# Rescheduling the attention divide, the output projection and the routing steps between attention units

A Trainium2 kernel in raw Bass, reviewed for correctness before it was run.

## The reference

~~~python
import numpy as np
import jax
import jax.numpy as jnp
def _softmax(x, axis=-1):
    return jax.nn.softmax(x, axis=axis)
def _gelu(x):
    return jax.nn.gelu(x, approximate=True)
def _silu(x):
    return jax.nn.silu(x)
def _sigmoid(x):
    return jax.nn.sigmoid(x)
def _layernorm(x, axis=-1, eps=1e-05):
    m = jnp.mean(x, axis=axis, keepdims=True)
    v = jnp.var(x, axis=axis, keepdims=True)
    return (x - m) / jnp.sqrt(v + eps)
def _scatter_add(tgt, idx, src, axis=0):
    return tgt.at[idx].add(src)
def _segment_sum(src, seg, n):
    return jax.ops.segment_sum(src, seg, n)
kernel_name = 'mk_seq_postln_d1_jaxref_r8_093476'
def setup_inputs(seed: int=0):
    np.random.seed(seed)
    _w = jnp.asarray
    def _L0_attn_setup():
        import jax, jax.numpy as jnp
        import numpy as np
        HIDDEN = 256
        HEADS = 16
        HEAD_DIM = HIDDEN // HEADS
        NEG = -10000000000.0
        key = jax.random.key(seed)
        k1, k2, k3 = jax.random.split(key, 3)
        x = jax.random.normal(k1, (2, 256, HIDDEN), dtype=jnp.float32)
        w_qkv = jax.random.normal(k2, (HIDDEN, 3 * HIDDEN), dtype=jnp.float32) / np.sqrt(HIDDEN)
        w_out = jax.random.normal(k3, (HIDDEN, HIDDEN), dtype=jnp.float32) / np.sqrt(HIDDEN)
        return {'x': x, 'w_qkv': w_qkv, 'w_out': w_out}
    _L0_attn_in = _L0_attn_setup()
    def _L0_ffn_setup():
        import jax, jax.numpy as jnp
        import numpy as np
        NUM_EXPERTS = 32
        TOP_K = 4
        HIDDEN = 256
        INTER = 96
        key = jax.random.key(seed)
        k1, k2, k3, k4 = jax.random.split(key, 4)
        hidden_states = jax.random.normal(k1, (4, 64, HIDDEN), dtype=jnp.float32)
        gate = jax.random.normal(k2, (HIDDEN, NUM_EXPERTS), dtype=jnp.float32) * 0.02
        gate_up_proj = jax.random.normal(k3, (NUM_EXPERTS, HIDDEN, 2 * INTER), dtype=jnp.float32) * 0.02
        down_proj = jax.random.normal(k4, (NUM_EXPERTS, INTER, HIDDEN), dtype=jnp.float32) * 0.02
        return {'hidden_states': hidden_states, 'gate': gate, 'gate_up_proj': gate_up_proj, 'down_proj': down_proj}
    _L0_ffn_in = _L0_ffn_setup()
    _d = {'L0_attn_x': _L0_attn_in['x'], 'L0_attn_w_qkv': _L0_attn_in['w_qkv'], 'L0_attn_w_out': _L0_attn_in['w_out'], 'L0_ffn_gate': _L0_ffn_in['gate'], 'L0_ffn_gate_up_proj': _L0_ffn_in['gate_up_proj'], 'L0_ffn_down_proj': _L0_ffn_in['down_proj']}
    _x0 = _d['L0_attn_x']
    _d['L0_attn_x'] = jax.random.normal(jax.random.fold_in(jax.random.key(seed), 1), (4, 512, 256), dtype=_x0.dtype)
    del _x0
    return _d
def reference(L0_attn_x, L0_attn_w_qkv, L0_attn_w_out, L0_ffn_gate, L0_ffn_gate_up_proj, L0_ffn_down_proj):
    def _L0_attn_ref(x, w_qkv, w_out):
        import jax, jax.numpy as jnp
        import numpy as np
        HIDDEN = 256
        HEADS = 16
        HEAD_DIM = HIDDEN // HEADS
        NEG = -10000000000.0
        b, s, _ = x.shape
        qkv = x @ w_qkv
        qkv = qkv.reshape(b, s, 3, HEADS, HEAD_DIM)
        q, k, v = (qkv[:, :, 0], qkv[:, :, 1], qkv[:, :, 2])
        scale = jnp.sqrt(jnp.float32(HEAD_DIM)).astype(x.dtype)
        q = q / scale
        scores = jnp.einsum('bqhd,bkhd->bhqk', q, k)
        causal_mask = jnp.arange(s)[:, None] >= jnp.arange(s)[None, :]
        scores = jnp.where(causal_mask[None, None], scores, NEG)
        attn = jax.nn.softmax(scores, axis=-1)
        out = jnp.einsum('bhqk,bkhd->bqhd', attn, v).reshape(b, s, HIDDEN)
        return out @ w_out
    def _L0_ffn_ref(hidden_states, gate, gate_up_proj, down_proj):
        import jax, jax.numpy as jnp
        import numpy as np
        NUM_EXPERTS = 32
        TOP_K = 4
        HIDDEN = 256
        INTER = 96
        batch_size = hidden_states.shape[0]
        x = hidden_states.reshape(-1, HIDDEN)
        num_tokens = x.shape[0]
        router_logits = jnp.einsum('TD,DE->TE', x, gate)
        routing_weights = jax.nn.softmax(router_logits.astype(jnp.float32), axis=-1)
        top_k_weights, top_k_indices = jax.lax.top_k(routing_weights, TOP_K)
        top_k_weights = top_k_weights / top_k_weights.sum(axis=-1, keepdims=True)
        top_k_weights = top_k_weights.astype(x.dtype)
        router_weights = jnp.zeros((num_tokens, NUM_EXPERTS), dtype=x.dtype)
        token_indices = jnp.broadcast_to(jnp.arange(num_tokens)[:, None], top_k_indices.shape)
        router_weights = router_weights.at[token_indices, top_k_indices].set(top_k_weights)
        gate_up = jnp.einsum('TD,EDF->TEF', x, gate_up_proj)
        g, u = jnp.split(gate_up, 2, axis=-1)
        gated = u * jax.nn.silu(g)
        next_states = jnp.einsum('TEF,EFD->TED', gated, down_proj)
        next_states = (next_states * router_weights[..., None]).sum(axis=1)
        return next_states.reshape(batch_size, -1, HIDDEN)
    x = L0_attn_x
    x = _layernorm(x + _L0_attn_ref(x, L0_attn_w_qkv, L0_attn_w_out), axis=-1)
    x = _layernorm(x + _L0_ffn_ref(x, L0_ffn_gate, L0_ffn_gate_up_proj, L0_ffn_down_proj), axis=-1)
    return x
_drawn_inputs = setup_inputs
def setup_inputs(seed=0):
    import zlib
    import numpy as np
    out = dict(_drawn_inputs(seed))
    spreads = {}
    factors = {'L0_ffn_gate': 8.0, 'L0_ffn_gate_up_proj': 8.0, 'L0_ffn_down_proj': 8.0}
    for name, (base, spread) in spreads.items():
        noise = np.random.default_rng([zlib.crc32(name.encode()), seed]).standard_normal(out[name].shape)
        drawn = base * np.exp(spread * noise) if base else spread * noise
        out[name] = jnp.asarray(drawn.astype(out[name].dtype))
    for name, factor in factors.items():
        out[name] = (out[name] * factor).astype(out[name].dtype)
    return out
~~~

## The kernel before

This version passed the check below.

~~~python
from contextlib import ExitStack
import concourse.bass as bass
from concourse import mybir
ALU = mybir.AluOpType
ACT = mybir.ActivationFunctionType
AX = mybir.AxisListType
F32 = mybir.dt.float32
BF16 = mybir.dt.bfloat16
I32 = mybir.dt.int32
B, S, D = 4, 512, 256
H, HD = 16, 16
NE, FF = 32, 96
NT = B * S // 128
EPS = 1e-5
RG = 3
LAG = 5
NPT = 2
TOPK = 4
TILES = B * S * TOPK // 128 + NE - 1
CAP = B * S + 128
ROW = D + 4
NXG = 14
NY = 6
PADDING = 1 << 20
LN_EXP_SET = 6
class Queue:
    def __init__(self, sem):
        self.sem = sem
        self.count = 0
        self.items = []
        self.seen = {}
    def wait(self, *tickets):
        for t in tickets:
            if t is None:
                continue
            sem, value = t
            if self.seen.get(id(sem), 0) < value:
                self.seen[id(sem)] = value
                self.items.append(lambda e, sem=sem, value=value: e.wait_ge(sem, value))
    def put(self, fn, *tickets):
        self.wait(*tickets)
        self.items.append(fn)
    def do(self, fn, *tickets):
        self.wait(*tickets)
        self.count += 1
        self.items.append(lambda e: fn(e).then_inc(self.sem, 1))
        return (self.sem, self.count)
    def dma(self, fn, lane, *tickets):
        self.wait(*tickets)
        lane.count += 16
        self.items.append(lambda e: fn(e).then_inc(lane.sem, 16))
        return (lane.sem, lane.count)
    def run(self, e):
        for item in self.items:
            item(e)
class Lane:
    def __init__(self, sem):
        self.sem = sem
        self.count = 0
def build(nc, x, w_qkv, w_out, gate, gup, dwn, out):
    ctx = ExitStack()
    with ctx:
        def sb(name, shape, dt):
            return ctx.enter_context(nc.sbuf_tensor(name, shape, dt))
        def sem(name):
            return ctx.enter_context(nc.semaphore(name))
        base = (nc.sbuf_base + 63) // 64 * 64
        region = 159 * 1024
        sb("region", [128, (region + 64) // 4], F32)
        place = [base]
        def at(name, shape, dt):
            n = 2 if dt == BF16 else 4
            for d in shape[1:]:
                n *= d
            t = nc.alloc_sbuf_tensor_at(name, shape, dt, offset=place[0])
            place[0] += (n + 63) // 64 * 64
            assert place[0] <= base + region, (name, place[0] - base)
            return t
        X = sb("X", [128, NT, D], F32)
        GT = sb("GT", [128, 2, NE], F32)
        MX = sb("MX", [128, 2, 8, 4], F32)
        NM = sb("NM", [32, 2, 2, 128], BF16)
        ST = sb("ST", [128, NT, 6], F32)
        MV = sb("MV", [128, NT, 2], F32)
        RS = sb("RS", [128, NT], F32)
        RZ = sb("RZ", [128, NT], F32)
        VE = sb("VE", [128, NT], F32)
        idf = sb("idf", [128, 128], F32)
        idb = sb("idb", [128, 128], BF16)
        mneg = sb("mneg", [128, 128], BF16)
        X1T = sb("X1T", [128, 2, S], F32)
        XP = sb("XP", [128, 2, TOPK, ROW], F32)
        LG = sb("LG", [128, 4, NE], F32)
        T8 = sb("T8", [128, 4, 8], F32)
        IX = sb("IX", [128, 4, 8], mybir.dt.uint32)
        IE = sb("IE", [128, 16], F32)
        OH = sb("OH", [128, 16, NE], F32)
        MB = sb("MB", [128, NT, NE], BF16)
        POS = sb("POS", [128, 4, NE], F32)
        BASE = sb("BASE", [128, 2, NE], F32)
        RF = sb("RF", [128, 16], F32)
        RI = sb("RI", [128, 2, 16], I32)
        EW = sb("EW", [128, 4, TOPK], F32)
        SW = sb("SW", [128, 4], F32)
        DS = sb("DS", [128, NT * TOPK], I32)
        iot = sb("iot", [128, NE], F32)
        jcol = sb("jcol", [128, 1], F32)
        ones = sb("ones", [128, 128], BF16)
        low = sb("low", [128, 128], BF16)
        ui = sb("ui", [NE, 2 * NE], BF16)
        onef = sb("onef", [128, NE], F32)
        pad = sb("pad", [128, ROW], F32)
        NC = sb("NC", [NE, 4], F32)
        NI = sb("NI", [NE, 2], I32)
        NB = sb("NB", [NE, 128], BF16)
        EN = sb("EN", [128, 2 * NE], F32)
        JK = sb("JK", [128, 2, NE], F32)
        TF = sb("TF", [128, 8], F32)
        TI = sb("TI", [128, 4], I32)
        FI = sb("FI", [1, NE], I32)
        DM = sb("DM", [1, 1], F32)
        GU = at("GU", [128, NE * 2 * 2 * FF], F32)
        DN = at("DN", [FF, NE * 4 * FF], F32)
        XG = at("XG", [128, NXG, ROW], F32)
        XGT = at("XGT", [128, 2, 2, 128], F32)
        SG = at("SG", [128, 2, FF], F32)
        HH = at("HH", [128, 2, FF], F32)
        HT = at("HT", [FF, 2, 128], F32)
        Y = at("Y", [128, NY, D], F32)
        place[0] = base + NE // 2 * 2 * 2 * FF * 4
        PT = at("PT", [128, NPT, 5, 512], F32)
        QS = at("QS", [128, RG, 8, S], BF16)
        KS = at("KS", [128, RG, 8, S], BF16)
        XT = at("XT", [128, 2, 2, S], F32)
        WQ = at("WQ", [128, 2, 3 * D], F32)
        PA = at("PA", [128, 2, 3, 512], BF16)
        RE = at("RE", [128, 2, 512], F32)
        V = at("V", [128, 2, 4, H // 2, 7 * HD], F32)
        AT = at("AT", [128, 2, 2, 512], F32)
        WO = at("WO", [128, 2, D], F32)
        RC = at("RC", [128, 512], F32)
        place[0] = base
        YL = at("YL", [128, NT // 2, 2, TOPK, D], F32)
        PS = ctx.enter_context(nc.psum_tensor("PS", [128, 8, 512], F32))
        SC = nc.dram_tensor("scratch_qk", [2, 3, 256, B * S], BF16)
        XS = nc.dram_tensor("scratch_slots", [NE * CAP + 128, ROW], F32)
        YK = nc.dram_tensor("scratch_y", [B * S * TOPK, D], F32)
        pe, act, dve, pool, sp = (Queue(sem(f"s_{n}")) for n in ("pe", "act", "dve", "pool", "sp"))
        lanes = {}
        def lane(name):
            if name not in lanes:
                lanes[name] = Lane(sem(f"l_{name}"))
            return lanes[name]
        z2 = pool.do(lambda e: e.memset(ones[:, :], 1.0))
        z0 = pool.do(lambda e: e.memset(idf[:, :], 1.0))
        t_idf = pool.do(lambda e: e.affine_select(out=idf[:, :], in_=idf[:, :], compare_op=ALU.is_equal, fill=0.0,
                                                  base=0, pattern=[[1, 128]], channel_multiplier=-1), z0)
        z1 = pool.do(lambda e: e.memset(mneg[:, :], 0.0))
        t_mneg = pool.do(lambda e: e.affine_select(out=mneg[:, :], in_=mneg[:, :], compare_op=ALU.is_ge, fill=-1e30,
                                                   base=0, pattern=[[-1, 128]], channel_multiplier=1), z1)
        t_idb = pool.do(lambda e: e.tensor_copy(idb[:, :], idf[:, :]), t_idf)
        act.put(lambda e: e.add_instruction(mybir.InstLoadActFuncSet(
            name=nc.get_next_instruction_name(), engine=mybir.EngineType.Activation, act_func_set_id=LN_EXP_SET,
            ins=[], outs=[])))
        xr = x.rearrange("b (t p) d -> p (b t) d", p=128)
        t_x = []
        for b in range(B):
            t_x.append(sp.dma(lambda e, b=b: e.dma_start(X[:, 4 * b:4 * b + 4, :], xr[:, 4 * b:4 * b + 4, :]), lane(f"x{b}")))
            if b == 0:
                t_wq = sp.dma(lambda e: e.dma_start(WQ[:, :, :], w_qkv.rearrange("(c p) n -> p c n", p=128)), lane("wq"))
        t_low = pool.do(lambda e: e.affine_select(out=low[:, :], in_=ones[:, :], compare_op=ALU.is_gt, fill=0.0,
                                                  base=0, pattern=[[1, 128]], channel_multiplier=-1), z2)
        z3 = pool.do(lambda e: e.affine_select(out=ui[:, 0:NE], in_=ones[0:NE, 0:NE], compare_op=ALU.is_ge, fill=0.0,
                                               base=0, pattern=[[1, NE]], channel_multiplier=-1), z2)
        t_ui = pool.do(lambda e: e.affine_select(out=ui[:, NE:2 * NE], in_=ones[0:NE, 0:NE], compare_op=ALU.is_equal,
                                                 fill=0.0, base=0, pattern=[[1, NE]], channel_multiplier=-1), z3)
        t_iot = pool.do(lambda e: e.iota(iot[:, :], pattern=[[1, NE]], base=0, channel_multiplier=0,
                                         allow_small_or_imprecise_dtypes=True))
        t_jcol = pool.do(lambda e: e.iota(jcol[:, :], pattern=[[0, 1]], base=0, channel_multiplier=1,
                                          allow_small_or_imprecise_dtypes=True))
        t_ds = pool.do(lambda e: e.iota(DS[:, :], pattern=[[128 * TOPK, NT], [1, TOPK]], base=0,
                                        channel_multiplier=TOPK))
        t_onef = pool.do(lambda e: e.memset(onef[:, :], 1.0))
        z4 = pool.do(lambda e: e.memset(pad[:, :], 0.0))
        t_pad = pool.do(lambda e: e.memset(pad[:, D + 1:D + 2].bitcast(I32), PADDING), z4)
        t_xp0 = pool.do(lambda e: e.memset(XP[:, :, :, D + 2:ROW], 0.0))
        t_base = {-1: dve.do(lambda e: e.tensor_scalar(BASE[:, 1, :], iot[:, :], float(CAP), None, ALU.mult), t_iot)}
        gu4 = GU[:, :].rearrange("p (x c n) -> p x c n", x=NE, c=2)
        def load_gu(a, b, name, *tickets):
            for c in range(2):
                t = sp.dma(lambda e, c=c: e.dma_start(
                    gu4[:, a:b, c, :], gup[a:b, 128 * c:128 * c + 128, :].rearrange("x p n -> p x n")),
                    lane(name), *tickets)
            return t
        for n in range(2):
            t_one = sp.dma(lambda e, n=n: e.dma_start(
                KS[96 + n:97 + n, :, :, :].rearrange("p r h (q c) -> p (r h q) c", c=128),
                ones[0:4 * 8 * RG, :]), lane("one"), z2)
        for o in (1, 2, 3, 5, 6):
            t_v1 = pool.do(lambda e, o=o: e.memset(V[:, :, :, :, HD * o:HD * o + HD], float(o in (2, 6))))
        misc = {"n": 0, 6: None, 7: None}
        def misc_bank():
            misc["n"] += 1
            return 6 + misc["n"] % 2
        flip = {"n": 0}
        def evac(o, i, *tickets, both=False):
            flip["n"] += 1
            if flip["n"] % 2:
                return act.do(lambda e: e.activation(o, i, ACT.Copy), *tickets)
            return dve.do(lambda e: e.tensor_copy(o, i), *tickets)
        t_xt = {}
        xt_free = {}
        def unit_xt(b, c):
            k = misc_bank()
            for q in range(4):
                t = pe.do(lambda e, q=q: e.transpose(PS[:, k, 128 * q:128 * q + 128],
                                                     X[:, 4 * b + q, 128 * c:128 * c + 128], idf[:, :]),
                          misc[k], t_idf, t_x[b])
            misc[k] = t_xt[b, c] = evac(XT[:, b % 2, c, :], PS[:, k, :], t, xt_free.get(b - 2))
        part = {"n": 0, "free": [None, None], "re": [None, None]}
        t_sc = {}
        def unit_qk(b, m):
            k = misc_bank()
            for c in range(2):
                t = pe.do(lambda e, c=c: e.matmul(PS[:, k, :], WQ[:, c, 128 * m:128 * m + 128],
                                                  XT[:, b % 2, c, :], start=(c == 0), stop=(c == 1)),
                          misc[k], t_wq, t_xt[b, c])
            r = part["n"] % 2
            part["n"] += 1
            sc = 0.25 if m < 2 else 1.0
            t1 = act.do(lambda e: e.activation(PA[:, r, 0, :], PS[:, k, :], ACT.Copy, scale=sc), t, part["free"][r])
            t2 = dve.do(lambda e: e.scalar_tensor_tensor(out=RE[:, r, :], in0=PS[:, k, :], scalar=sc,
                                                         in1=PA[:, r, 0, :], op0=ALU.mult, op1=ALU.subtract),
                        t1, part["re"][r])
            misc[k] = t2
            t3 = act.do(lambda e: e.activation(PA[:, r, 1, :], RE[:, r, :], ACT.Copy), t2, part["free"][r])
            t4 = pool.do(lambda e: e.tensor_tensor(PA[:, r, 2, :], RE[:, r, :], PA[:, r, 1, :], ALU.subtract), t3)
            part["re"][r] = t4
            rows = 128 * (m % 2)
            part["free"][r] = t_sc[b, m] = sp.dma(
                lambda e: e.dma_start(SC[m // 2, :, rows:rows + 128, S * b:S * b + S].rearrange("q f t -> f q t"),
                                      PA[:, r, :, :]), lane(f"sc{r}"), t1, t4)
        t_v = {}
        def unit_v(b, half):
            k = misc_bank()
            for q in range(2):
                tt = 4 * b + 2 * half + q
                for c in range(2):
                    t = pe.do(lambda e, q=q, c=c, tt=tt: e.matmul(
                        PS[:, k, 256 * q:256 * q + 256], XT[:, b % 2, c, 128 * (tt % 4):128 * (tt % 4) + 128],
                        WQ[:, c, 512:768], start=(c == 0), stop=(c == 1)), misc[k], t_wq, t_xt[b, c])
            xt_free[b] = t
            for o in range(2):
                t1 = act.do(lambda e, o=o: e.activation(
                    V[:, b % 2, 2 * half:2 * half + 2, :, 4 * HD * o:4 * HD * o + HD],
                    PS[:, k, :].rearrange("p (q m x d) -> p q m x d", q=2, x=2, d=HD)[:, :, :, o, :],
                    ACT.Copy), t, t_v1, pv_done.get(8 * (b - 1) - 1))
            misc[k] = t_v[b, half] = t1
        KPART = [0, 0, 0, 1, 1, 2]
        QPART = [0, 1, 2, 0, 1, 0]
        t_ld = {}
        st_done = {}
        mx_done = {}
        def load_group(g):
            b, half = g // 2, g % 2
            r = g % RG
            w = [st_done.get(g - RG)]
            for n, (dst, parts, m) in enumerate(((QS, QPART, half), (KS, KPART, 2 + half))):
                for s in range(6):
                    src = SC[n, parts[s], 128 * half:128 * half + 128, S * b:S * b + S]
                    t = sp.dma(lambda e, dst=dst, s=s, src=src: e.dma_start(
                        dst[16 * s:16 * s + 16, r, :, :], src.rearrange("(h d) t -> d h t", d=HD)),
                        lane(f"ld{r}"), t_sc[b, m], *w)
            t_ld[g] = t
        bank_mx = [None, None]
        mx_free = [None, None]
        nmx = {"n": 0}
        def max_unit(i, u):
            g, r = i // 4, (i // 4) % RG
            k = nmx["n"] % 2
            nmx["n"] += 1
            h0 = 2 * (i % 4)
            if u < 2:
                todo = [(h0 + u, 3, 0)]
            elif u < 4:
                todo = [(h0 + u - 2, 2, 0), (h0 + u - 2, 0, 384)]
            else:
                todo = [(h0, 1, 0), (h0 + 1, 1, 256)]
            for h, qt, at in todo:
                n = 128 * (qt + 1)
                pe.put(lambda e, h=h, qt=qt, at=at, n=n: e.matmul(
                    PS[:, k, at:at + n], QS[0:96, r, h, 128 * qt:128 * qt + 128], KS[0:96, r, h, 0:n],
                    start=True, stop=True), bank_mx[k], t_ld[g])
                t = pe.do(lambda e, at=at, n=n: e.matmul(
                    PS[:, k, at + n - 128:at + n], idb[:, :], mneg[:, :], start=False, stop=True,
                    skip_group_check=True), t_idb, t_mneg)
            w = (t, mx_free[g % 2])
            M = MX[:, g % 2, :, :]
            if u < 4:
                for h, qt, at in todo:
                    n = 128 * (qt + 1)
                    t = dve.do(lambda e, h=h, qt=qt, at=at, n=n: e.tensor_reduce(
                        M[:, h, qt:qt + 1], PS[:, k, at:at + n], AX.X, ALU.max), *w)
            else:
                t = dve.do(lambda e: e.tensor_reduce(
                    M[:, h0:h0 + 2, 1], PS[:, k, :].rearrange("p (h n) -> p h n", h=2), AX.X, ALU.max), *w)
            bank_mx[k] = mx_done[g] = t
        nm_free = [None, None]
        t_nm = {}
        def send_max(g):
            r = g % RG
            k = misc_bank()
            t = pe.do(lambda e: e.transpose(PS[0:32, k, 0:128], MX[:, g % 2, :, :].rearrange("p h q -> p (h q)"),
                                            idf[:, :]), misc[k], mx_done[g], t_idf)
            mx_free[g % 2] = t
            t1 = dve.do(lambda e: e.tensor_scalar(NM[:, g % 2, 0, :], PS[0:32, k, 0:128], -1.0, None, ALU.mult),
                        t, nm_free[g % 2])
            t2 = dve.do(lambda e: e.scalar_tensor_tensor(
                out=NM[:, g % 2, 1, :], in0=PS[0:32, k, 0:128], scalar=-1.0, in1=NM[:, g % 2, 0, :],
                op0=ALU.mult, op1=ALU.subtract), t1)
            misc[k] = t2
            for n in range(2):
                t = sp.dma(lambda e, n=n: e.dma_start(
                    QS[96 + n:97 + n, r, :, :].rearrange("p h (q c) -> p (h q) c", c=128),
                    NM[:, g % 2, n, :]), lane(f"nm{g % 2}"), t2, st_done.get(g - RG))
            nm_free[g % 2] = t_nm[g] = t
        bank_st = [None] * 2
        nst = {"n": 0}
        pv_done = {}
        t_p = {}
        def st_unit(p, u):
            g, r, h0 = p // 4, (p // 4) % RG, 2 * (p % 4)
            k = nst["n"] % 2
            nst["n"] += 1
            if u < 2:
                todo = [(h0 + u, 0, 0)]
            elif u < 4:
                todo = [(h0 + u - 2, 1, 0), (h0 + u - 2, 3, 384)]
            else:
                todo = [(h0, 2, 0), (h0 + 1, 2, 256)]
            for h, j, at in todo:
                n = 512 - 128 * j
                t = pe.do(lambda e, h=h, j=j, at=at, n=n: e.matmul(
                    PS[:, 2 + k, at:at + n], KS[0:98, r, h, 128 * j:128 * j + 128], QS[0:98, r, h, 128 * j:512],
                    start=True, stop=True), bank_st[k], t_ld[g], t_nm[g], t_one)
            if u == 4:
                st_done[g] = t
            o = PT[:, p % NPT, u, :]
            t = act.do(lambda e: e.activation(o, PS[:, 2 + k, :], ACT.Exp), t, pv_done.get(p - NPT))
            bank_st[k] = t
            d = o.rearrange("p (a c) -> p a c", c=128)
            d = d[:, 0:1, :] if u < 2 else (d[:, 0:4:3, :] if u < 4 else d[:, 0:4:2, :])
            t_p[p, u] = pool.do(lambda e: e.affine_select(
                out=d, in_=d, compare_op=ALU.is_ge, fill=0.0, base=0,
                pattern=[[0, 1 if u < 2 else 2], [1, 128]], channel_multiplier=-1), t)
        bank_pv = [(), ()]
        rc_free = [None]
        at_done = {}
        at_free = {}
        t_x1 = {}
        PV_SPLIT = [0, 2, 4, 6, 7, 8]
        def pv_unit(p, n):
            b, m = p // 8, p % 8
            todo = []
            for h in range(2):
                todo += [(h, 0, h, 0), (h, 1, 2 + h, 0), (h, 3, 2 + h, 384), (h, 2, 4, 256 * h)]
            todo.sort(key=lambda x: x[2])
            for i in range(PV_SPLIT[n], PV_SPLIT[n + 1]):
                h, j, u, at = todo[i]
                c = 512 - 128 * j
                t = pe.do(lambda e, i=i, h=h, j=j, u=u, at=at, c=c: e.matmul(
                    PS[0:64, 4 + p % 2, 128 * j:512], V[:, b % 2, j, m, 3 * HD * h:3 * HD * h + 4 * HD],
                    PT[:, p % NPT, u, at:at + c], start=(i == 0), stop=True, skip_group_check=(i > 0)),
                    *bank_pv[p % 2], t_p[p, u], t_v[b, j // 2], t_v1)
            if n < 4:
                return
            pv_done[p] = t
            q = 32 * (m % 4)
            o = AT[:, b % 2, m // 4, :]
            t1 = dve.do(lambda e: e.tensor_copy(o[q:q + 32, :], PS[0:32, 4 + p % 2, :]), t, at_free.get(b - 2))
            t2 = act.do(lambda e: e.activation(RC[q:q + 32, :], PS[32:64, 4 + p % 2, :], ACT.Copy), t, rc_free[0])
            bank_pv[p % 2] = (t1, t2)
            if m % 4 == 3:
                for s in range(2):
                    c = slice(256 * s, 256 * s + 256)
                    t = dve.do(lambda e, c=c: e.reciprocal(RC[:, c], RC[:, c]), t2)
                    at_done[b, s] = rc_free[0] = dve.do(lambda e, c=c: e.tensor_tensor(o[:, c], o[:, c], RC[:, c],
                                                                                       ALU.mult), t, t1)
        norm = {}
        def normalise(a, t):
            s = a
            for q in range(2):
                t1 = dve.do(lambda e, q=q: e.bn_stats(ST[:, s + q, :], X[:, a + q, :]), t)
            for q in range(2):
                t2 = dve.do(lambda e, q=q: e.bn_aggr(MV[:, s + q, :], ST[:, s + q, :]), t1)
            ve, y = VE[:, s:s + 2], RS[:, s:s + 2]
            t = dve.do(lambda e: e.tensor_scalar(ve, MV[:, s:s + 2, 1], EPS, None, ALU.add), t2)
            t = act.do(lambda e: e.activation(y, ve, ACT.Ln), t)
            norm[a] = act.do(lambda e: e.activation(y, y, ACT.Exp, scale=-0.5), t)
        def normalise_end(a):
            s = a
            ve, y, z = VE[:, s:s + 2], RS[:, s:s + 2], RZ[:, s:s + 2]
            t = dve.do(lambda e: e.scalar_tensor_tensor(out=z, in0=y, scalar=-0.5, in1=ve, op0=ALU.mult,
                                                        op1=ALU.mult), norm[a])
            t = dve.do(lambda e: e.tensor_tensor(z, z, y, ALU.mult), t)
            t = dve.do(lambda e: e.scalar_tensor_tensor(out=y, in0=z, scalar=1.5, in1=y, op0=ALU.add,
                                                        op1=ALU.mult), t)
            t = dve.do(lambda e: e.scalar_tensor_tensor(out=z, in0=MV[:, s:s + 2, 0], scalar=-1.0, in1=y,
                                                        op0=ALU.mult, op1=ALU.mult), t)
            return [act.do(lambda e, q=q: e.activation(X[:, a + q, :], X[:, a + q, :], ACT.Identity,
                                                       bias=RZ[:, s + q:s + q + 1], scale=RS[:, s + q:s + q + 1]), t)
                    for q in range(2)]
        def unit_proj(b, half):
            k = misc_bank()
            for q in range(2):
                tt = 2 * half + q
                for c in range(2):
                    t = pe.do(lambda e, q=q, c=c, tt=tt: e.matmul(
                        PS[:, k, 256 * q:256 * q + 256], AT[:, b % 2, c, 128 * tt:128 * tt + 128], WO[:, c, :],
                        start=(c == 0), stop=(c == 1)), misc[k], t_wo, at_done[b, half])
            if half == 1:
                at_free[b] = t
            a = 4 * b + 2 * half
            xx = X[:, a:a + 2, :].rearrange("p t d -> p (t d)")
            t = dve.do(lambda e: e.tensor_tensor(xx, PS[:, k, :], xx, ALU.add), t)
            misc[k] = t
            normalise(a, t)
            if half == 1:
                for a in (4 * b, 4 * b + 2):
                    t_x1[a], t_x1[a + 1] = normalise_end(a)
        t_x1t = {}
        x1t_free = {}
        lists = {"free": [None, None], "ri": [None, None]}
        row_done = {}
        rows_ready = {}
        def unit_x1t(b, c):
            k = misc_bank()
            for q in range(4):
                t = pe.do(lambda e, q=q: e.transpose(
                    PS[:, k, 128 * q:128 * q + 128], X[:, 4 * b + q, 128 * c:128 * c + 128], idf[:, :]),
                    misc[k], t_x1[4 * b + q])
            misc[k] = t_x1t[b, c] = evac(X1T[:, c, :], PS[:, k, :], t, x1t_free.get(b - 1))
        def unit_route(b):
            k = misc_bank()
            for q in range(4):
                for c in range(2):
                    t = pe.do(lambda e, q=q, c=c: e.matmul(
                        PS[:, k, NE * q:NE * q + NE], X1T[:, c, 128 * q:128 * q + 128], GT[:, c, :],
                        start=(c == 0), stop=(c == 1)), misc[k], t_x1t[b, c], t_gt)
            x1t_free[b] = t
            t = dve.do(lambda e: e.tensor_copy(LG[:, :, :].rearrange("p q n -> p (q n)"), PS[:, k, 0:4 * NE]), t)
            misc[k] = t
            for q in range(4):
                t1 = dve.do(lambda e, q=q: e.max(T8[:, q, :], LG[:, q, :]), t)
            for q in range(4):
                t2 = dve.do(lambda e, q=q: e.max_index(IX[:, q, :], T8[:, q, :], LG[:, q, :]), t1)
            t = dve.do(lambda e: e.tensor_tensor(EW[:, :, :], T8[:, :, 0:TOPK],
                                                 T8[:, :, 0:1].broadcast_to([128, 4, TOPK]), ALU.subtract), t1)
            t_e = act.do(lambda e: e.activation(EW[:, :, :], EW[:, :, :], ACT.Exp), t)
            t = dve.do(lambda e: e.tensor_copy(IE[:, :].rearrange("p (q k) -> p q k", k=TOPK), IX[:, :, 0:TOPK]), t2)
            t_oh = dve.do(lambda e: e.tensor_tensor(
                OH[:, :, :], iot[:, :].unsqueeze(1).broadcast_to([128, 16, NE]),
                IE[:, :].unsqueeze(2).broadcast_to([128, 16, NE]), ALU.is_equal), t, t_iot)
            def chosen(e):
                with nc.allow_low_precision(reason="sums of 0 and at most one 1"):
                    return e.tensor_reduce(MB[:, 4 * b:4 * b + 4, :],
                                           OH[:, :, :].rearrange("p (q k) x -> p q x k", k=TOPK), AX.X, ALU.add)
            t = dve.do(chosen, t_oh)
            k2 = misc_bank()
            for q in range(5):
                for p in range(min(q + 1, 4)):
                    w = low if p == q else ones
                    t3 = pe.do(lambda e, q=q, p=p, w=w: e.matmul(
                        PS[:, k2, NE * q:NE * q + NE], w[:, :], MB[:, 4 * b + p, :], start=(p == 0),
                        stop=(p == min(q, 3))), misc[k2], t, t_low)
            t_s = dve.do(lambda e: e.tensor_reduce(SW[:, :], EW[:, :, :], AX.X, ALU.add), t_e)
            t_s = dve.do(lambda e: e.reciprocal(SW[:, :], SW[:, :]), t_s)
            t = dve.do(lambda e: e.tensor_tensor(
                POS[:, :, :], PS[:, k2, 0:4 * NE].rearrange("p (q n) -> p q n", q=4),
                BASE[:, (b + 1) % 2, :].unsqueeze(1).broadcast_to([128, 4, NE]), ALU.add), t3, t_base[b - 1])
            misc[k2] = t_base[b] = dve.do(lambda e: e.tensor_tensor(
                BASE[:, b % 2, :], PS[:, k2, 4 * NE:5 * NE], BASE[:, (b + 1) % 2, :], ALU.add), t3)
            if b == B - 1:
                lists["fi"] = dve.do(lambda e: e.tensor_copy(FI[:, :], BASE[0:1, (B - 1) % 2, :]), t_base[b])
            t = dve.do(lambda e: e.tensor_tensor(
                OH[:, :, :].rearrange("p (q k) x -> p q k x", k=TOPK),
                OH[:, :, :].rearrange("p (q k) x -> p q k x", k=TOPK),
                POS[:, :, :].unsqueeze(2).broadcast_to([128, 4, TOPK, NE]), ALU.mult), t)
            t = dve.do(lambda e: e.tensor_reduce(RF[:, :], OH[:, :, :], AX.X, ALU.add), t)
            t_row = dve.do(lambda e: e.tensor_copy(RI[:, b % 2, :], RF[:, :]), t, lists["ri"][b % 2])
            row_done[b] = (t_s, t_row)
        def unit_rows(b, q, part):
            t_s, t_row = row_done[b]
            r = q % 2
            tt = 4 * b + q
            if part == 0:
                t4 = act.do(lambda e, r=r, tt=tt: e.activation(
                    XP[:, r, :, 0:D], X[:, tt, :].unsqueeze(1).broadcast_to([128, TOPK, D]), ACT.Copy),
                    t_x1[tt], lists["free"][r])
                t5 = dve.do(lambda e, r=r, q=q: e.tensor_scalar(
                    XP[:, r, :, D:D + 1], EW[:, q, :].unsqueeze(2), SW[:, q:q + 1], None, ALU.mult),
                    t_s, lists["free"][r])
                t6 = pool.do(lambda e, r=r, tt=tt: e.tensor_copy(
                    XP[:, r, :, D + 1:D + 2].bitcast(I32), DS[:, TOPK * tt:TOPK * tt + TOPK].unsqueeze(2)),
                    t_ds, lists["free"][r])
                rows_ready[b, q] = (t4, t5, t6, t_row, t_xp0)
            for n in (2 * part, 2 * part + 1):
                t = pool.dma(lambda e, r=r, n=n, q=q: e.indirect_dma_start(
                    out=XS[:, :], out_offset=bass.IndirectOffsetOnAxis(
                        ap=RI[:, b % 2, TOPK * q + n:TOPK * q + n + 1], axis=0),
                    in_=XP[:, r, n, :], in_offset=None), lane(f"xs{r}"), *rows_ready[b, q])
            if part == 1:
                lists["free"][r] = lists["ri"][b % 2] = t
        later = []
        rows = []
        start = {}
        for b in range(B):
            todo = [lambda b=b, c=c: unit_xt(b, c) for c in range(2)]
            todo += [lambda b=b, m=m: unit_qk(b, m) for m in (0, 2, 1, 3)]
            vs = [lambda b=b, v=v: unit_v(b, v) for v in range(2)]
            if b < 1:
                for f in todo + vs:
                    f()
                    if b == 0 and len(t_sc) == 2 and 0 not in t_ld:
                        load_group(0)
                if b == 0:
                    load_group(1)
            else:
                start[max(8 * b - 12, 0)] = todo
                start[8 * b - 1] = vs
        t_wo = sp.dma(lambda e: e.dma_start(WO[:, :, :], w_out.rearrange("(c p) n -> p c n", p=128)), lane("wo"))
        t_gt = sp.dma(lambda e: e.dma_start(GT[:, :, :], gate.rearrange("(c p) n -> p c n", p=128)), lane("gt"))
        t_fill0 = sp.dma(lambda e: e.dma_start(XS[NE * CAP:NE * CAP + 128, :], pad[:, :]), lane("dummy"), t_pad)
        n_pairs = 8 * B
        for i in range(n_pairs + LAG + 1):
            if i == 10:
                t_gu = [load_gu(0, NE // 2, "gu0")]
            later += start.get(i, [])
            if i % 4 == 0 and 0 < i // 4 <= n_pairs // 4:
                send_max(i // 4 - 1)
            if i >= 4 and (i + 3) % 4 == 0 and 2 <= (i + 3) // 4 < 2 * B:
                load_group((i + 3) // 4)
            for u in range(5):
                if i < n_pairs:
                    max_unit(i, u)
                if 0 <= i - LAG < n_pairs:
                    st_unit(i - LAG, u)
                if 0 <= i - LAG - 1 < n_pairs:
                    pv_unit(i - LAG - 1, u)
                if later and u in (1, 3):
                    later.pop(0)()
                elif rows and u in (0, 2) and (i - LAG - 1) % 8 < 7 and (i - LAG - 1) // 8 - 1 in row_done:
                    rows.pop(0)()
            if i - LAG - 1 >= 0 and (i - LAG - 1) % 8 == 7:
                b = (i - LAG - 1) // 8
                later += [lambda b=b, v=v: unit_proj(b, v) for v in range(2)]
                later += [lambda b=b, c=c: unit_x1t(b, c) for c in range(2)]
                later += [lambda b=b: unit_route(b)]
                if b < B - 1:
                    rows += [lambda b=b, q=q, n=n: unit_rows(b, q, n) for q in range(4) for n in range(2)]
        for f in later:
            f()
        bank = {0: bank_mx[0], 1: bank_mx[1], 2: bank_st[0], 3: bank_st[1], 4: None, 5: None,
                6: misc[6], 7: misc[7]}
        last = (bank_mx[0], bank_mx[1], bank_st[0], bank_st[1], *bank_pv[0], *bank_pv[1])
        t_end = pv_done[n_pairs - 1]
        t_st = st_done[2 * B - 1]
        t_dn = []
        for n in range(4):
            t_dn.append(sp.dma(lambda e, n=n: e.dma_start(
                DN[:, :].rearrange("p (x n) -> p x n", x=NE)[:, 8 * n:8 * n + 8, 0:D],
                dwn[8 * n:8 * n + 8].rearrange("x p n -> p x n")), lane(f"dn{n}"), t_end, t_st))
        t_gu.append(load_gu(NE // 2, NE, "gu1", t_end, t_st))
        t_fill = {}
        def fill(x):
            def go(e):
                v = e.value_load(FI[0:1, x:x + 1], min_val=0, max_val=NE * CAP - 128)
                return e.dma_start(XS[bass.ds(v, 128), :], pad[:, :])
            q = act if 18 <= x < 27 else sp
            t_fill[x] = q.dma(go, lane(f"fill{x}"), lists["fi"], t_pad)
        for q in range(2):
            for n in range(2):
                unit_rows(B - 1, q, n)
        for x in range(22):
            fill(x)
        k = misc_bank()
        for tt in range(NT):
            t = pe.do(lambda e, tt=tt: e.matmul(PS[0:NE, k, 0:1], MB[:, tt, :], ones[:, 0:1], start=(tt == 0),
                                                stop=(tt == NT - 1)), misc[k], t_base[B - 1])
        t = dve.do(lambda e: e.tensor_scalar(NI[:, 0:1], PS[0:NE, k, 0:1], 127.0, None, ALU.add), t)
        misc[k] = t
        t = dve.do(lambda e: e.tensor_scalar(NI[:, 1:2], NI[:, 0:1], 7, None, ALU.logical_shift_right), t)
        t = dve.do(lambda e: e.tensor_copy(NC[:, 0:1], NI[:, 1:2]), t)
        t = dve.do(lambda e: e.tensor_scalar(NB[:, :], ones[0:NE, :], NC[:, 0:1], None, ALU.mult), t, t_ui)
        k = misc_bank()
        t = pe.do(lambda e: e.matmul(PS[:, k, 0:2 * NE], NB[:, :], ui[:, :], start=True, stop=True), misc[k], t, t_ui)
        t = dve.do(lambda e: e.tensor_copy(EN[:, :], PS[:, k, 0:2 * NE]), t)
        misc[k] = t
        t = dve.do(lambda e: e.scalar_tensor_tensor(out=JK[:, 0, :], in0=EN[:, 0:NE], scalar=jcol[:, 0:1],
                                                    in1=onef[:, :], op0=ALU.is_le, op1=ALU.mult,
                                                    accum_out=TF[:, 0:1]), t, t_jcol, t_onef)
        t = dve.do(lambda e: e.scalar_tensor_tensor(out=JK[:, 1, :], in0=EN[:, 0:NE], scalar=jcol[:, 0:1],
                                                    in1=EN[:, NE:2 * NE], op0=ALU.is_le, op1=ALU.mult,
                                                    accum_out=TF[:, 1:2]), t)
        t = dve.do(lambda e: e.tensor_tensor(TF[:, 2:3], jcol[:, :], TF[:, 1:2], ALU.subtract), t)
        t = dve.do(lambda e: e.tensor_scalar(TF[:, 3:4], TF[:, 0:1], float(NE), 128.0, ALU.is_lt, ALU.mult), t)
        t = dve.do(lambda e: e.tensor_tensor(TF[:, 2:3], TF[:, 2:3], TF[:, 3:4], ALU.mult), t)
        t = dve.do(lambda e: e.scalar_tensor_tensor(out=TF[:, 4:5], in0=TF[:, 0:1], scalar=float(CAP),
                                                    in1=TF[:, 2:3], op0=ALU.mult, op1=ALU.add), t)
        t = dve.do(lambda e: e.tensor_scalar(TF[:, 5:6], TF[:, 0:1], float(NE - 1), float(4 * FF), ALU.min,
                                             ALU.mult), t)
        t_ti = dve.do(lambda e: e.tensor_copy(TI[:, 0:2], TF[:, 4:6]), t)
        for q in range(2, 4):
            for n in range(2):
                unit_rows(B - 1, q, n)
            for x in range(22, 24) if q == 2 else range(24, 27):
                fill(x)
        act.do(lambda e: e.activation(DM[:, :], idf[0:1, 0:1], ACT.Silu), t_idf)
        t_lists = lists["free"]
        t_xg, xg_free, y_free = {}, {}, {}
        def load_tile(j):
            def go(e):
                v = e.value_load(TI[j:j + 1, 0:1], min_val=0, max_val=NE * CAP)
                return e.dma_start(XG[:, j % NXG, :], XS[bass.ds(v, 128), :])
            t_xg[j] = sp.dma(go, lane(f"xg{j % NXG}"), t_ti, t_fill0, *t_lists,
                             *[t_fill[x] for x in range(min(j + 1, NE))], xg_free.get(j - NXG), t_end, t_st)
        sv = {}
        def stage_a(j):
            k = j % 2
            for c in range(2):
                t = pe.do(lambda e, c=c: e.transpose(PS[:, k, 128 * c:128 * c + 128],
                                                     XG[:, j % NXG, 128 * c:128 * c + 128], idf[:, :]),
                          bank[k], t_xg[j], *last)
            bank[k] = sv["xgt", j] = dve.do(lambda e: e.tensor_copy(
                XGT[:, j % 2, :, :].rearrange("p c n -> p (c n)"), PS[:, k, 0:256]), t, sv.get(("gu", j - 2)))
        def offsets(j):
            def go(e):
                sv["r", j] = e.value_load(TI[j:j + 1, 1:2], min_val=0, max_val=(NE - 1) * 4 * FF)
            return go
        def stage_b(j):
            k = 2 + j % 2
            for c in range(2):
                t = pe.do(lambda e, c=c: e.matmul(PS[:, k, 0:2 * FF], XGT[:, j % 2, c, :],
                                                  GU[:, bass.ds(sv["r", j] + 2 * FF * c, 2 * FF)], start=(c == 0),
                                                  stop=(c == 1)), bank[k], sv["xgt", j], *t_gu)
            sv["gu", j] = t
            if j + 1 < TILES:
                pe.put(offsets(j + 1))
            t = act.do(lambda e: e.activation(SG[:, j % 2, :], PS[:, k, 0:FF], ACT.Silu), t, sv.get(("h", j - 2)))
            bank[k] = sv["h", j] = dve.do(lambda e: e.scalar_tensor_tensor(
                out=HH[:, j % 2, :], in0=PS[:, k, FF:2 * FF], scalar=XG[:, j % NXG, D:D + 1],
                in1=SG[:, j % 2, :], op0=ALU.mult, op1=ALU.mult), t, sv.get(("hh", j - 2)))
        def stage_c(j):
            k = 4 + j % 2
            sv["hh", j] = t = pe.do(lambda e: e.transpose(PS[0:FF, k, 0:128], HH[:, j % 2, :], idf[:, :]),
                                    bank[k], sv["h", j])
            bank[k] = sv["ht", j] = act.do(lambda e: e.activation(HT[:, j % 2, :], PS[0:FF, k, 0:128], ACT.Copy),
                                           t, sv.get(("dn", j - 2)))
        def stage_d(j):
            k = 6 + j % 2
            t = pe.do(lambda e: e.matmul(PS[:, k, 0:D], HT[:, j % 2, :], DN[:, bass.ds(sv["r", j], D)],
                                         start=True, stop=True), bank[k], sv["ht", j], *t_dn)
            sv["dn", j] = t
            o, i = Y[:, j % NY, :], PS[:, k, 0:D]
            bank[k] = t = act.do(lambda e: e.activation(o, i, ACT.Copy), t, y_free.get(j - NY))
            sv["y", j] = xg_free[j] = y_free[j] = pool.dma(lambda e: e.indirect_dma_start(
                out=YK[:, :], out_offset=bass.IndirectOffsetOnAxis(
                    ap=XG[:, j % NXG, D + 1:D + 2].bitcast(I32), axis=0),
                in_=Y[:, j % NY, :], in_offset=None, bounds_check=B * S * TOPK - 1, oob_is_err=False),
                lane(f"y{j % NY}"), t)
        for j in range(NXG):
            load_tile(j)
            if j % 2 and j // 2 < 5:
                fill(27 + j // 2)
        bank[6], bank[7] = misc[6], misc[7]
        pe.put(offsets(0), t_ti)
        for i in range(TILES + 3):
            if i < TILES:
                stage_a(i)
            if 0 <= i - 1 < TILES:
                stage_b(i - 1)
            if 0 <= i - 2 < TILES:
                stage_c(i - 2)
            if 0 <= i - 3:
                stage_d(i - 3)
                if i - 3 + NXG < TILES:
                    load_tile(i - 3 + NXG)
        act.put(lambda e: e.add_instruction(mybir.InstLoadActFuncSet(
            name=nc.get_next_instruction_name(), engine=mybir.EngineType.Activation, act_func_set_id=LN_EXP_SET,
            ins=[], outs=[])))
        t_y = [y_free[j] for j in range(TILES - NY, TILES)]
        outr = out.rearrange("b (t p) d -> p (b t) d", p=128)
        ykr = YK[:, :].rearrange("(t p k) d -> p t k d", p=128, k=TOPK)
        t_yl = {}
        for a in range(0, NT, 2):
            for q in range(2):
                t_yl[a] = sp.dma(lambda e, a=a, q=q: e.dma_start(YL[:, a // 2, q, :, :], ykr[:, a + q, :, :]),
                                 lane(f"yl{a // 2}"), *t_y)
        def finish(a):
            r, t = a // 2, t_yl[a]
            y = YL[:, r, :, :, :]
            t0 = pool.do(lambda e: e.tensor_tensor(y[:, 1, 0:2, :], y[:, 1, 0:2, :], y[:, 1, 2:4, :], ALU.add), t)
            t1 = dve.do(lambda e: e.tensor_tensor(y[:, 0, 0:2, :], y[:, 0, 0:2, :], y[:, 0, 2:4, :], ALU.add), t)
            t1 = dve.do(lambda e: e.tensor_tensor(y[:, :, 0, :], y[:, :, 0, :], y[:, :, 1, :], ALU.add), t0, t1)
            t = dve.do(lambda e: e.tensor_tensor(X[:, a:a + 2, :], X[:, a:a + 2, :], y[:, :, 0, :],
                                                          ALU.add), t1, t_x1[a], t_x1[a + 1])
            normalise(a, t)
        def store(a):
            _, t = normalise_end(a)
            return sp.dma(lambda e: e.dma_start(outr[:, a:a + 2, :], X[:, a:a + 2, :]), lane("out"), t)
        for a in range(0, NT, 2):
            finish(a)
            if a:
                store(a - 2)
        sp.wait(store(NT - 2))
        block = ctx.enter_context(nc.Block())
        @block.sync
        def _(e):
            sp.run(e)
        @block.tensor
        def _(e):
            pe.run(e)
        @block.scalar
        def _(e):
            act.run(e)
        @block.vector
        def _(e):
            dve.run(e)
        @block.gpsimd
        def _(e):
            pool.run(e)
_INS = ['L0_attn_x', 'L0_attn_w_qkv', 'L0_attn_w_out', 'L0_ffn_gate', 'L0_ffn_gate_up_proj', 'L0_ffn_down_proj']
def kernel(**inputs):
    import numpy as _np
    import concourse.bacc as _bacc
    from concourse import mybir as _mybir
    from concourse.bass_utils import run_bass_kernel_spmd as _run
    nc = _bacc.Bacc("TRN2", target_bir_lowering=False, num_devices=1)
    arrays, args = {}, []
    for name in _INS:
        a = _np.ascontiguousarray(inputs[name])
        arrays[f"in_{name}_dram"] = a
        args.append(nc.dram_tensor(f"in_{name}_dram", a.shape, _mybir.dt.from_np(a.dtype), kind="ExternalInput").ap())
    args.append(nc.dram_tensor("out_0_dram", (B, S, D), F32, kind="ExternalOutput").ap())
    build(nc, *args)
    r = _run(nc, [arrays], core_ids=[0])
    return r.results[0]["out_0_dram"]
~~~

## The change

The change spreads Vector-heavy work more evenly through the attention loop, so that in-order engines do not stall on long dependency chains. The second half of each softmax division is queued as the next deferred unit. Routing is split into a choosing unit and a placing unit, and empty slots in the `later` queue give normalisation and expert choice time to finish before their consumers are issued.

~~~diff
--- before.py
+++ after.py
@@ -380,13 +380,18 @@
             t1 = dve.do(lambda e: e.tensor_copy(o[q:q + 32, :], PS[0:32, 4 + p % 2, :]), t, at_free.get(b - 2))
             t2 = act.do(lambda e: e.activation(RC[q:q + 32, :], PS[32:64, 4 + p % 2, :], ACT.Copy), t, rc_free[0])
             bank_pv[p % 2] = (t1, t2)
             if m % 4 == 3:
-                for s in range(2):
+                def divide(s):
                     c = slice(256 * s, 256 * s + 256)
-                    t = dve.do(lambda e, c=c: e.reciprocal(RC[:, c], RC[:, c]), t2)
-                    at_done[b, s] = rc_free[0] = dve.do(lambda e, c=c: e.tensor_tensor(o[:, c], o[:, c], RC[:, c],
-                                                                                       ALU.mult), t, t1)
+                    t = dve.do(lambda e: e.reciprocal(RC[:, c], RC[:, c]), t2)
+                    at_done[b, s] = rc_free[0] = dve.do(lambda e: e.tensor_tensor(o[:, c], o[:, c], RC[:, c],
+                                                                                  ALU.mult), t, t1)
+                divide(0)
+                if p == n_pairs - 1:
+                    divide(1)
+                else:
+                    later.insert(0, lambda: divide(1))
         norm = {}
         def normalise(a, t):
             s = a
             for q in range(2):
@@ -431,8 +436,9 @@
         t_x1t = {}
         x1t_free = {}
         lists = {"free": [None, None], "ri": [None, None]}
         row_done = {}
+        chose = {}
         rows_ready = {}
         def unit_x1t(b, c):
             k = misc_bank()
             for q in range(4):
@@ -465,8 +471,11 @@
                 with nc.allow_low_precision(reason="sums of 0 and at most one 1"):
                     return e.tensor_reduce(MB[:, 4 * b:4 * b + 4, :],
                                            OH[:, :, :].rearrange("p (q k) x -> p q x k", k=TOPK), AX.X, ALU.add)
             t = dve.do(chosen, t_oh)
+            chose[b] = (t, t_e, t_oh)
+        def unit_place(b):
+            t, t_e, t_oh = chose[b]
             k2 = misc_bank()
             for q in range(5):
                 for p in range(min(q + 1, 4)):
                     w = low if p == q else ones
@@ -511,8 +520,10 @@
                     in_=XP[:, r, n, :], in_offset=None), lane(f"xs{r}"), *rows_ready[b, q])
             if part == 1:
                 lists["free"][r] = lists["ri"][b % 2] = t
         later = []
+        def pause():
+            pass
         rows = []
         start = {}
         for b in range(B):
             todo = [lambda b=b, c=c: unit_xt(b, c) for c in range(2)]
@@ -553,10 +564,13 @@
                     rows.pop(0)()
             if i - LAG - 1 >= 0 and (i - LAG - 1) % 8 == 7:
                 b = (i - LAG - 1) // 8
                 later += [lambda b=b, v=v: unit_proj(b, v) for v in range(2)]
+                later += [pause] * 2
                 later += [lambda b=b, c=c: unit_x1t(b, c) for c in range(2)]
                 later += [lambda b=b: unit_route(b)]
+                later += [pause] * 2
+                later += [lambda b=b: unit_place(b)]
                 if b < B - 1:
                     rows += [lambda b=b, q=q, n=n: unit_rows(b, q, n) for q in range(4) for n in range(2)]
         for f in later:
             f()
~~~

## The check

The check is the build for the chip, then a run in the instruction-level simulator with its race detector on. The run must end, and the outputs must be finite and agree with the reference within bounds. The ways it can end:

A. it passes
B. a data race: two accesses to the same memory (SBUF, PSUM or DRAM) that nothing orders, a PSUM bank conflict among them
C. a semaphore race: a wait that different increments can meet, or an increment or clear that is not ordered with a wait and can change what the wait sees
D. deadlock or hang: instructions wait on each other for ever, whether the build finds the cycle, the simulator stops, or the run times out
E. NaN or inf turns up in an output or on the way
F. wrong values: finite, but they differ from the reference by more than the check allows
G. a read of memory that was never written or still holds another tile's data, or an access out of bounds
H. the build refuses the kernel: no space, an operand or instruction that the hardware rules do not allow, or a check of the builder such as low-precision accumulation
I. the chip stops the program with an error

## The review, before the run

**Deferred divide.** `later.insert(0, lambda: divide(1))` runs at u=4. The next pop is u=1 of the following trip, before `pv_unit(p + 1, 4)` reads `rc_free[0]` for its write of `RC`. The ticket is therefore the second divide's, and `RC` is safe. `unit_proj` stands behind the divide in the queue, so `at_done[b, 1]` is current. The last pair divides at once. The closures hold their own `c`, `t1`, `t2` and `o`. Safe.

**Split routing.** `OH`, `EW` and `MB` pass from `unit_route(b)` to `unit_place(b)` with no other route between. `chose[b]` carries the tickets. Each half takes its own `misc_bank()`, waits on `misc[k]` and updates it. Safe.

**Queue backlog against other consumers.** `later` pops twice per trip, at u=1 and u=3. A batch now appends ten items instead of five, plus two divides.
- `t_sc` for batch 3 is complete at i=15, and `load_group(7)` needs it at i=25. Safe.
- `unit_v(2)` is emitted at i=21 and first used at i=22. `unit_v(3)` is emitted at i=28 and used at i=30. Tight but safe.
- `at_free[0]` is set at i=16 and needed at i=22. `at_free[1]` is set at i=23 and needed at i=30. Safe.

**The `rows` queue (least trusted).** It pops only at u in (0, 2), when `(i - LAG - 1) % 8 < 7` and `(i - LAG - 1) // 8 - 1 in row_done`. `row_done[b]` is now set by `unit_place(b)`, at the end of the longer list. Nothing after the loop drains `rows`; only `for f in later` does.

Before the change:
- Route 0 popped at i=17 u=1, which left room for seven of the eight row units.
- Route 1 popped at i=24 u=1 and left nine places for the remaining nine units.
- Route 2 popped at i=32 u=1 and left nine places for eight. It just fitted.

After the change:
- Batch 0: i=14 divide, qk; i=15 qk, proj; i=16 proj, pause; i=17 pause, x1t; i=18 divide, x1t; i=19 route, pause; i=20 pause, place at u=3. The window ends at i=20, so no row units are emitted.
- Batch 1: place pops at i=27 u=3. Only i=28 remains, which gives two pops. Both go to batch 0, q=0.
- Batch 2: i=30 divide, proj; i=31 proj, pause; i=32 pause, x1t; i=33 x1t, route; i=34 divide, pause; i=35 pause, place at u=3. Only i=36 remains, which gives two more pops, batch 0, q=1. Trip 37 has remainder 7.

Four of the 24 queued `unit_rows` calls are emitted and twenty are dropped. Ten of the first twelve token tiles never reach `XS`. The counts in `BASE`, `FI` and `TI` still include them, so `load_tile` reads slots that neither a scatter nor the padding `fill` wrote. Those DRAM bytes are NaN in the simulator. They enter `XG`, the PE transposes and the expert matmuls. The `YK` rows of the missing tokens are also never written, yet `YL` loads them all and `finish` adds them into `X`.

The four emitted calls are stale too. At i=28 `EW` and `SW` hold batch 1's weights. At i=36 `EW` holds batch 2's weights, and `RI[:, 0, :]` holds batch 2's slots.

**Races from the late rows.** At i=36 the scatter reads `RI` after `t5`, a later Vector count than the `RI` write of `unit_place(2)`, so the two are ordered. `EW` and `SW` are ordered through waits already in the Vector queue. That write of `RI[:, 0, :]` also waits for `lists["ri"][0]`. No race is seen.

**Deadlock and build.** No ticket is missing and no dictionary key is absent. Every wait is on an increment already emitted, so the program should build and run to the end.

The remaining doubt is naming: NaN on the way, or a refused read of unwritten DRAM.

A 3%, B 4%, C 1%, D 2%, E 69%, F 6%, G 13%, H 1%, I 1%.

Forecast: E

## The result

The version produced NaN or inf.

~~~text
NonfiniteError: scratch_slots has 28860 nan elements, 86.71875%
~~~

## The repair

A later version passed the same check. Against the failing version:

~~~diff
--- before.py
+++ after.py
@@ -560,8 +560,8 @@
                     pv_unit(i - LAG - 1, u)
                 if later and u in (1, 3):
                     later.pop(0)()
-                elif rows and u in (0, 2) and (i - LAG - 1) % 8 < 7 and (i - LAG - 1) // 8 - 1 in row_done:
-                    rows.pop(0)()
+                elif rows and rows[0][0] in row_done:
+                    unit_rows(*rows.pop(0))
             if i - LAG - 1 >= 0 and (i - LAG - 1) % 8 == 7:
                 b = (i - LAG - 1) // 8
                 later += [lambda b=b, v=v: unit_proj(b, v) for v in range(2)]
@@ -571,7 +571,9 @@
                 later += [pause] * 2
                 later += [lambda b=b: unit_place(b)]
                 if b < B - 1:
-                    rows += [lambda b=b, q=q, n=n: unit_rows(b, q, n) for q in range(4) for n in range(2)]
+                    rows += [(b, q, n) for q in range(4) for n in range(2)]
+        for r in rows:
+            unit_rows(*r)
         for f in later:
             f()
         bank = {0: bank_mx[0], 1: bank_mx[1], 2: bank_st[0], 3: bank_st[1], 4: None, 5: None,
~~~

## Why

The fault is a gate that the longer `later` list outran. The row units of batches 0 to 2 were issued only by `elif rows and u in (0, 2) and (i - LAG - 1) % 8 < 7 and (i - LAG - 1) // 8 - 1 in row_done:`. For batch b this opens only after `row_done[b]` is set, and it closes after trips 20, 28 and 36 for batches 0, 1 and 2. Nothing after the loop drained `rows`; `for f in later` drained `later` alone.

The version before the change fitted with almost no slack. Its routing popped at trips 17, 24 and 32, all at u=1. That left 7, 9 and 9 row slots for 24 units.

The change adds seven entries up to and including the step that sets `row_done`: two deferred divides, four pauses and the separate `unit_place`. At two pops a trip, `row_done` is set seven pops later, at trips 20, 27 and 35, all at u=3. The remaining slots are 0, 2 and 2. Four `unit_rows` calls are emitted and twenty vanish while the kernel is being built. The waits still close, so the run proceeds.

Each call scatters 2 × 128 rows. With batch 3's eight calls, 12 of 32 calls reach `XS`, which is 3072 of 8192 rows. `BASE`, `FI` and `TI` still count all 8192, so the padding starts behind slots that nobody filled.

The message fits one `load_tile` read. Such a read covers 128 × `ROW` = 128 × 260 = 33280 elements. Of these, 28860 = 111 × 260 are NaN, so 111 rows of 128 were unwritten and 17 were written. One token tile contributes 128 × 4 / 32 = 16 rows per expert on average. About 17 written rows is what the first 128 slots of one expert would hold if, of the eight token tiles of batches 0 and 1, only tile 0 of batch 0 had been scattered there. The message does not say which load it was.

In the repair, `elif rows and rows[0][0] in row_done:` is the cure. It ties each unit to its own batch and drops the trip window and the limit to u in (0, 2). Counted out, batch 0's eight units run from trip 20 u=4 to trip 23 u=0. Batch 1's run from trip 27 u=4 to trip 29 u=3, and batch 2's from trip 35 u=4 to trip 37 u=1. Each set ends before the next `unit_route` overwrites the single `EW`, so the stale weights of the late calls go too. The tuples in `rows` exist so that this gate can read the batch.

`for r in rows: unit_rows(*r)` is a safety net that finds an empty list by this count. Alone it would not have cured the kernel: batch 0's late rows would go through `RI[:, 0, :]`, which by then holds batch 2's slots (not run).

The deferred divide, the pauses and the split of routing stay in the passing version. They exposed the gate but are not wrong in themselves. No run shows whether the four stale calls alone would have exceeded the bounds.

## On a chip

Yes, by the code: the forty scatters of the twenty dropped calls are missing from the program itself, so a chip would load whatever those `scratch_slots` rows held before and use it as activations, weights and destination indices. The missing tokens' rows of `scratch_y` would also be left unwritten, or overwritten through stray indices that pass the bounds check, and still be added into the output. Nothing shown says what unwritten DRAM holds on a chip, so wrong finite values without any error are possible as well as NaN.

## The review in hindsight

The review was right, in cause and in letter. The deciding step was to count pops of `later` trip by trip, both before and after the change, and to set the trip at which `row_done` is set against the end of the `rows` window: "Four of the 24 queued `unit_rows` calls are emitted and twenty are dropped." Counting the old version as well showed that it had fitted with one slot to spare.

The review expected the NaN to travel through `XG` and the matmuls. The tool names `scratch_slots` itself, which is the source of that path. The reported share could have been roughly predicted from the same count: one token tile gives about 16 rows per expert, so the first loaded tile should be about seven eighths unwritten. The review stopped before that figure, which cost it nothing.

## What to carry to other kernels

When deferred work shares issue slots with other work, count the slots that each queue still has after the change, and check that every queue is drained or asserted empty at the end. A work item whose gate closes on a loop index can be dropped while the kernel is being built, with no missing wait to show it. Gate each item on its own producer, as `rows[0][0] in row_done` does, and check that the items finish before a reused input such as `EW` or `RI` is rewritten.
